# A change to a kernel

A Trainium2 kernel in Tile for eight cores. Each change is traced through the code before it is run; then its result is given, and at the end why.

## The inputs

From the reference program:

~~~python
kernel_name = 'mk_seq_preln_d1_jaxref_r8_37118f'
~~~

The reference program's inputs, by name, type and shape, before any split over the cores:

~~~text
L0_attn_x: bfloat16 [8, 512, 128]
L0_attn_w_q: bfloat16 [128, 1024]
L0_attn_w_kv: bfloat16 [128, 2048]
L0_attn_w_out: bfloat16 [1024, 128]
L0_attn_b_out: bfloat16 [128]
L0_attn_sort_w: bfloat16 [1, 12, 128, 64]
L0_ffn_attn_nw: bfloat16 [128]
L0_ffn_attn_nb: bfloat16 [128]
L0_ffn_wg: bfloat16 [128, 8]
L0_ffn_inter_w: bfloat16 [8, 128, 512]
L0_ffn_inter_b: bfloat16 [8, 512]
L0_ffn_output_w: bfloat16 [8, 512, 128]
L0_ffn_output_b: bfloat16 [8, 128]
L0_ffn_res_inter_w: bfloat16 [128, 512]
L0_ffn_res_inter_b: bfloat16 [512]
L0_ffn_res_output_w: bfloat16 [512, 128]
L0_ffn_res_output_b: bfloat16 [128]
L0_ffn_res_coef: bfloat16 [128, 2]
~~~

## The kernel

This version passes the check below.

~~~python
import numpy as np
import ml_dtypes
from concourse import bass, mybir
DT = mybir.dt
ACT = mybir.ActivationFunctionType
ALU = mybir.AluOpType
AX = mybir.AxisListType
ENG = mybir.EngineType
NEG = -30000.0
ORDER = ((0, 0), (1, 0), (2, 0), (0, 1), (1, 1), (2, 1), (3, 0), (3, 1))
def input_shard_spec():
    return {"L0_attn_x": (("core_a", "core_b", "hbm"), None, None)}
def _consts():
    p = np.arange(128)
    ident = np.eye(128, dtype=np.float32)
    c = np.arange(64)
    u = (p % 32) // 8
    mask_s = np.where(((c[None, :] % 32) // 8) == u[:, None], 0.0, NEG)
    cb = c // 8
    d = cb[None, :] - u[:, None]
    mid = (d >= 0) & (d <= 2) & (c[None, :] < 48)
    first = mid & ~((p[:, None] < 32) & (c[None, :] < 8))
    last = mid & ~((p[:, None] >= 96) & (c[None, :] >= 40))
    ml = [np.where(m, 0.0, NEG) for m in (first, mid, last)]
    tri = (p[:, None] < p[None, :]).astype(np.float32)
    bf = ml_dtypes.bfloat16
    c1 = np.concatenate([ident.astype(bf).view(np.uint16), ident.astype(np.float16).view(np.uint16)], axis=1).view(bf)
    b16 = np.concatenate([-ident, mask_s] + ml + [tri, np.ones((128, 128)), -np.ones((128, 128))], axis=1).astype(bf)
    sel = np.zeros((128, 8, 128), np.float32)
    for e in range(8):
        sel[32 * (e % 4) + e, e, :] = 1.0
    bind = (p[:, None] // 8 == np.arange(16)[None, :]).astype(np.float32)
    rev = np.broadcast_to(8.0 - np.arange(8), (128, 8))
    f32 = np.concatenate([bind, rev, -np.ones((128, 128)), ident], axis=1)
    before = (np.arange(8)[None, :] < np.arange(8)[:, None]).astype(np.float32)
    return c1, b16, sel.reshape(128, 1024).astype(bf), f32.astype(np.float32), before.astype(np.float32)
def kernel(tc, ins, outs):
    nc = tc.nc
    F32, F16, BF = DT.float32, DT.float16, DT.bfloat16
    out = outs[0]
    c1_np, b16_np, sel_np, f32_np, before_np = _consts()
    c1_d = nc.inline_tensor(c1_np, name="c_c1")
    b16_d = nc.inline_tensor(b16_np, name="c_b16")
    sel_d = nc.inline_tensor(sel_np, name="c_sel")
    f32_d = nc.inline_tensor(f32_np, name="c_f32")
    bef_d = nc.inline_tensor(before_np, name="c_bef")
    pid = nc.sync.partition_id()
    with (
        tc.sbuf_pool(name="w", bufs=1) as W,
        tc.sbuf_pool(name="k", bufs=3) as K3,
        tc.psum_pool(name="ps", bufs=4) as PS,
        tc.psum_pool(name="pq", bufs=2) as PQ,
        tc.manual_schedule(engines={ENG.PE, ENG.Activation, ENG.DVE}),
    ):
        mm, act, V = nc.tensor.matmul, nc.scalar.activation, nc.vector
        def psum(shape=(128, 512), dtype=F32):
            return PS.tile(list(shape), dtype, tag="ps", name="ps")
        def pair():
            return PQ.tile([128, 2, 512], F32, tag="pq", name="pq")
        zz = W.tile([128, 512], BF, name="zz")
        V.memset(zz[:], 0.0)
        def warm(dst, n):
            for _ in range(n):
                mm(dst, zz[:, 0:128], zz[:, 0:dst.shape[1]], start=True, stop=True, skip_group_check=True)
        hot = pair()
        warm(hot[:, 0], 7)
        x_sb = W.tile([128, 4, 128], BF, name="x_sb")
        nc.sync.dma_start(x_sb[:], ins["L0_attn_x"][0].rearrange("(t p) d -> p t d", p=128))
        c1 = W.tile([128, 256], BF, name="c1")
        nc.scalar.dma_start(c1[:], c1_d[:, :])
        wq = W.tile([128, 1024], BF, name="wq")
        nc.sync.dma_start(wq[:], ins["L0_attn_w_q"][:, :])
        wk = W.tile([128, 1024], BF, name="wk")
        nc.scalar.dma_start(wk[:], ins["L0_attn_w_kv"][:, 0:1024])
        cf = W.tile([128, f32_np.shape[1]], F32, name="cf")
        nc.sync.dma_start(cf[:], f32_d[:, :])
        nc.scalar.preload_act_table_set("natural_log_exp_and_others")
        sw = W.tile([128, 2, 6, 64], BF, name="sw")
        sw_src = ins["L0_attn_sort_w"][0].rearrange("(q h) (s e) v -> h e s q v", h=2, s=2)
        for s in range(2):
            for h2 in range(2):
                nc.sync.dma_start(sw[h2 * 64:(h2 + 1) * 64, s], sw_src[h2, :, s])
        cb = W.tile([128, b16_np.shape[1]], BF, name="cb")
        nc.sync.dma_start(cb[:], b16_d[:, :])
        wv = W.tile([128, 1024], BF, name="wv")
        nc.sync.dma_start(wv[:], ins["L0_attn_w_kv"][:, 1024:2048])
        wo = W.tile([128, 8, 128], BF, name="wo")
        nc.sync.dma_start(wo[:], ins["L0_attn_w_out"].rearrange("(c p) d -> p c d", p=128))
        wgb = W.tile([128, 10], BF, name="wgb")
        nwb = W.tile([128, 2], BF, name="nwb")
        rbi = W.tile([128, 4], BF, name="rbi")
        bob = W.tile([128, 128], BF, name="bob")
        x32 = W.tile([128, 4, 128], F32, name="x32")
        epsb = W.tile([128, 2], F32, name="epsb")
        nc.gpsimd.memset(epsb[:, 0:1], 1e-5)
        nc.gpsimd.memset(epsb[:, 1:2], 1e-17)
        nc.gpsimd.tensor_copy(x32[:], x_sb[:])
        nc.gpsimd.dma_start(bob[:], ins["L0_attn_b_out"][:].partition_broadcast(128))
        nc.gpsimd.dma_start(wgb[:, 0:8], ins["L0_ffn_wg"][:, :])
        nc.gpsimd.dma_start(wgb[:, 8:10], ins["L0_ffn_res_coef"][:, :])
        nc.gpsimd.dma_start(nwb[:, 0:1], ins["L0_ffn_attn_nw"][:].unsqueeze(1))
        nc.gpsimd.dma_start(nwb[:, 1:2], ins["L0_ffn_attn_nb"][:].unsqueeze(1))
        nc.gpsimd.dma_start(rbi[:], ins["L0_ffn_res_inter_b"].rearrange("(c p) -> p c", p=128))
        bef = W.tile([1, 8], F32, name="bef")
        nc.sync.dma_start(bef[:], bef_d[bass.ds(pid, 1), :])
        wr1 = W.tile([128, 512], BF, name="wr1")
        nc.sync.dma_start(wr1[:], ins["L0_ffn_res_inter_w"][:, :])
        selt = W.tile([128, 8, 128], BF, name="selt")
        nc.sync.dma_start(selt[:], sel_d[:, :].rearrange("p (e m) -> p e m", e=8))
        w1 = W.tile([128, 8, 512], BF, name="w1")
        nc.sync.dma_start(w1[:], ins["L0_ffn_inter_w"].rearrange("e m i -> m e i"))
        b1 = W.tile([128, 512], BF, name="b1")
        b2 = W.tile([128, 128], BF, name="b2")
        w2 = W.tile([128, 4, 8, 128], BF, name="w2")
        w2_src = ins["L0_ffn_output_w"].rearrange("e (c p) d -> p c e d", p=128)
        for c in range(4):
            nc.sync.dma_start(w2[:, c], w2_src[:, c])
        wr2 = W.tile([128, 4, 128], BF, name="wr2")
        nc.sync.dma_start(wr2[:], ins["L0_ffn_res_output_w"].rearrange("(c p) d -> p c d", p=128))
        ident = c1[:, 0:128]
        i16 = c1[:, 128:256].bitcast(F16)
        negid = cb[:, 0:128]
        mask_s = cb[:, 128:192]
        mask_l = [cb[:, 192 + 64 * i:256 + 64 * i] for i in range(3)]
        tri = cb[:, 384:512]
        ones16 = cb[:, 512:640]
        neg16 = cb[:, 640:768]
        bind = cf[:, 0:16]
        rev = cf[:, 16:24]
        neg1 = cf[:, 24:152]
        id32 = cf[:, 152:280]
        XA = W.tile([128, 13312], F16, name="XA")
        xnT = XA[:, 0:544]
        nc.gpsimd.memset(xnT[:, 0:8], 0.0)
        nc.gpsimd.memset(xnT[:, 520:544], 0.0)
        nc.gpsimd.memset(b1[:], 0.0)
        nc.gpsimd.memset(b2[:], 0.0)
        nc.sync.dma_start(b1[0:8], ins["L0_ffn_inter_b"][:, :])
        nc.sync.dma_start(b2[0:8], ins["L0_ffn_output_b"][:, :])
        nc.sync.dma_start(b2[8:9], ins["L0_ffn_res_output_b"][:].unsqueeze(0))
        fT = W.tile([128, 512], BF, name="fT")
        nc.gpsimd.memset(fT[:], 0.0)
        ohb = W.tile([128, 4, 128], BF, name="ohb")
        nc.gpsimd.memset(ohb[:], 0.0)
        nwf = W.tile([128, 2], F32, name="nwf")
        nc.gpsimd.tensor_copy(nwf[:], nwb[:])
        wg32 = W.tile([128, 10], F32, name="wg32")
        nc.gpsimd.tensor_copy(wg32[:], wgb[:])
        rbf = W.tile([128, 4], F32, name="rbf")
        nc.gpsimd.tensor_copy(rbf[:], rbi[:])
        xb32 = W.tile([128, 4, 128], F32, name="xb32")
        nc.gpsimd.tensor_tensor(xb32[:], x32[:], bob[:].unsqueeze(1).broadcast_to([128, 4, 128]), ALU.add)
        st = W.tile([128, 4, 6], F32, name="st")
        mv = W.tile([128, 4, 2], F32, name="mv")
        lnv = W.tile([128, 4], F32, name="lnv")
        rs = W.tile([128, 4], F32, name="rs")
        mr = W.tile([128, 4], F32, name="mr")
        rm2 = W.tile([128, 2, 4], F32, name="rm2")
        rhl = W.tile([128, 2, 2, 4], BF, name="rhl")
        brs = W.tile([128, 4, 4, 16], BF, name="brs")
        xn16 = W.tile([128, 4, 128], F16, name="xn16")
        for t in range(4):
            V.bn_stats(st[:, t], x_sb[:, t])
        for t in range(4):
            V.bn_aggr(mv[:, t], st[:, t])
        act(lnv[:], mv[:, :, 1], ACT.Ln, bias=epsb[:, 0:1])
        act(rs[:], lnv[:], ACT.Exp, scale=-0.5)
        V.tensor_tensor(rm2[:, 1], mv[:, :, 0], rs[:], ALU.mult)
        V.tensor_scalar(xn16[:, 0], x_sb[:, 0], mv[:, 0, 0:1], rs[:, 0:1], ALU.subtract, ALU.mult)
        V.tensor_copy(rm2[:, 0], rs[:])
        V.tensor_scalar(xn16[:, 1], x_sb[:, 1], mv[:, 1, 0:1], rs[:, 1:2], ALU.subtract, ALU.mult)
        V.tensor_copy(rhl[:, 0], rm2[:])
        V.tensor_scalar(xn16[:, 2], x_sb[:, 2], mv[:, 2, 0:1], rs[:, 2:3], ALU.subtract, ALU.mult)
        V.tensor_tensor(rhl[:, 1], rm2[:], rhl[:, 0], ALU.subtract)
        V.tensor_scalar(xn16[:, 3], x_sb[:, 3], mv[:, 3, 0:1], rs[:, 3:4], ALU.subtract, ALU.mult)
        wqT = W.tile([128, 8, 128], BF, name="wqT")
        wkT = W.tile([128, 8, 128], BF, name="wkT")
        ptq = psum((128, 8, 128), BF)
        for j in range(8):
            nc.tensor.transpose(ptq[:, j], wq[:, j * 128:(j + 1) * 128], ident)
        nc.scalar.copy(wqT[:], ptq[:])
        ptk = psum((128, 8, 128), BF)
        for j in range(8):
            nc.tensor.transpose(ptk[:, j], wk[:, j * 128:(j + 1) * 128], ident)
        V.tensor_copy(wkT[:], ptk[:])
        warm(hot[:, 0, 0:256], 1)
        V.tensor_tensor(brs[:], bind.unsqueeze(1).unsqueeze(1).broadcast_to([128, 4, 4, 16]),
                        rhl[:].rearrange("p a k t -> p (a k) t").unsqueeze(3).broadcast_to([128, 4, 4, 16]), ALU.mult)
        ptx = psum((128, 512), F16)
        for t in range(4):
            nc.tensor.transpose(ptx[:, t * 128:(t + 1) * 128], xn16[:, t], i16)
        xTp = W.tile([128, 8, 64], F16, name="xTp")
        nc.scalar.copy(xTp[:], ptx[:].rearrange("p (v t) -> p t v", t=8))
        warm(hot[:, 0, 0:256], 3)
        B32 = W.tile([128, 2, 6, 64], F32, name="B32")
        pb = [psum(), psum()]
        for q in range(6):
            for side, wT in ((0, wqT), (1, wkT)):
                for h2 in range(2):
                    rows = slice(h2 * 64, h2 * 64 + 64)
                    mm(pb[h2][:, q * 64:(q + 1) * 64], wT[rows, q + 2], sw[rows, side, q], start=(side == 0), stop=(side == 1), skip_group_check=True, tile_position=(h2 * 64, 0))
        xbT = W.tile([128, 64], F32, name="xbT")
        pxb = psum()
        for hl in range(2):
            for t in range(4):
                mm(pxb[:, t * 16:(t + 1) * 16], x_sb[:, t], brs[:, 2 * hl, t], start=(hl == 0 and t == 0), stop=False, skip_group_check=True)
        for hl in range(2):
            mm(pxb[:, 0:64], neg16, brs[:, 2 * hl + 1].rearrange("p t b -> p (t b)"), start=False, stop=(hl == 1), skip_group_check=True)
        V.tensor_copy(xnT[:, 8:520], ptx[:])
        V.tensor_copy(xbT[:], pxb[:, 0:64])
        for h2 in range(2):
            nc.scalar.copy(B32[:, h2], pb[h2][:, 0:384].rearrange("p (q v) -> p q v", q=6))
        A = W.tile([128, 16, 128], F16, name="A")
        Aq = A[:, :].rearrange("p (q h) d -> p q h d", h=2)
        def emit_A(g, evs, mid=None):
            pa = [psum(), psum()]
            for j in range(4):
                for h2 in range(2):
                    rows = slice(h2 * 64, h2 * 64 + 64)
                    mm(pa[h2][:, j * 128:(j + 1) * 128], wqT[rows, 4 * g + j], wkT[rows, 4 * g + j], start=True, stop=True,
                       skip_group_check=True, tile_position=(h2 * 64, 0))
            for h2 in range(2):
                if h2 and mid:
                    mid()
                evs[h2](Aq[:, 4 * g:4 * g + 4, h2], pa[h2][:].rearrange("p (j d) -> p j d", j=4))
        warm(hot[:, 0, 0:256], 2)
        emit_A(0, (nc.scalar.copy, nc.scalar.copy))
        pk = []
        for k in range(2):
            pr = psum()
            for h2 in range(2):
                mm(pr[h2 * 64:h2 * 64 + 64, 0:192], xbT[:], B32[:, h2, 3 * k:3 * k + 3].rearrange("p q v -> p (q v)"), start=True, stop=True)
            pk.append(pr[:, 0:192].rearrange("p (q v) -> p q v", q=3))
        rm = [W.tile([128, 3], F32, name=f"rm{k}") for k in range(2)]
        rx = [W.tile([128, 3, 64], F32, name=f"rx{k}") for k in range(2)]
        rr = [W.tile([128, 3], F32, name=f"rr{k}") for k in range(2)]
        R16 = [W.tile([128, 3, 64], F16, name=f"R16{k}") for k in range(2)]
        RT = [W.tile([128, 3, 128], F16, name=f"RT{k}") for k in range(2)]
        G = W.tile([128, 16, 512], F16, name="G")
        def emit_G(k, on_v):
            pg = pair()
            for j in range(2):
                mm(pg[:, j], A[:, 2 * k + j], xnT[:, 8:520], start=True, stop=True)
            sc = 1.0 if k < 2 else 0.125
            if on_v is None:
                act(G[:, 2 * k], pg[:, 0], ACT.Copy, scale=sc)
                V.tensor_scalar(G[:, 2 * k + 1], pg[:, 1], sc, None, ALU.mult)
            elif on_v:
                V.tensor_scalar(G[:, 2 * k:2 * k + 2], pg[:], sc, None, ALU.mult)
            else:
                act(G[:, 2 * k:2 * k + 2], pg[:], ACT.Copy, scale=sc)
        Xv = XA[:, 544:544 + 6144].rearrange("p (h u t) -> p t h u", h=12, t=8)
        def emit_Xr(half, m):
            px = [psum(), psum()]
            for t2 in range(2):
                rows = slice(t2 * 64, t2 * 64 + 64)
                mm(px[t2][:, 0:384], xnP[rows, m], RT[half][rows].rearrange("p q u -> p (q u)"), start=True, stop=True, tile_position=(t2 * 64, 0))
            for t2 in range(2):
                (V.tensor_copy if t2 else nc.scalar.copy)(Xv[:, 2 * m + t2, half * 6:half * 6 + 6], px[t2][:, 0:384].rearrange("p (h u) -> p h u", h=6))
        def emit_RT(k):
            ptr = psum((128, 3, 128), F16)
            for q in range(3):
                for t2 in range(2):
                    nc.tensor.transpose(ptr[t2 * 64:t2 * 64 + 64, q], R16[k][:, q], i16)
            V.tensor_copy(RT[k][:], ptr[:])
        XT = W.tile([128, 4, 12, 128], F16, name="XT")
        def emit_XT(t, k, ev):
            pt = psum((128, 6, 128), F16)
            for j in range(6):
                o = 544 + (6 * k + j) * 512 + t * 128
                nc.tensor.transpose(pt[:, j], XA[:, o:o + 128], i16)
            ev(XT[:, t, 6 * k:6 * k + 6], pt[:])
        xs = W.tile([128, 2, 4, 128], F16, name="xs")
        def emit_xs():
            for s in range(2):
                pt = psum((128, 4, 128), F16)
                for t in range(4):
                    o = 32 * s + t * 128
                    nc.tensor.transpose(pt[:, t], xnT[:, o:o + 128], i16)
                V.tensor_copy(xs[:, s], pt[:])
        wvT = W.tile([128, 8, 128], BF, name="wvT")
        VO = W.tile([128, 16, 128], F16, name="VO")
        VOq = VO[:, :].rearrange("p (q h) d -> p q h d", h=2)
        def emit_wvT():
            pt = psum((128, 8, 128), BF)
            for j in range(8):
                nc.tensor.transpose(pt[:, j], wv[:, j * 128:(j + 1) * 128], ident)
            V.tensor_copy(wvT[:], pt[:])
        def emit_VO(g):
            pa = psum()
            h2, lo = g % 2, (g // 2) * 4
            rows = slice(h2 * 64, h2 * 64 + 64)
            for j in range(4):
                mm(pa[:, j * 128:(j + 1) * 128], wvT[rows, lo + j], wo[rows, lo + j], start=True, stop=True, skip_group_check=True)
            act(VOq[:, lo:lo + 4, h2], pa[:].rearrange("p (j d) -> p j d", j=4), ACT.Copy, scale=64.0)
        def emit_Ra(k):
            V.tensor_reduce(rm[k][:], pk[k], AX.X, ALU.max)
        def emit_Rb(k):
            V.tensor_scalar(rm[k][:], rm[k][:], 0.0, None, ALU.max)
        def emit_Rc(k):
            V.scalar_tensor_tensor(rx[k][:], pk[k], 0.0, rm[k][:].unsqueeze(2).broadcast_to([128, 3, 64]), ALU.max, ALU.subtract)
            act(rx[k][:], rx[k][:], ACT.Exp)
        def emit_R2a(k):
            V.tensor_reduce(rr[k][:], rx[k][:], AX.X, ALU.add)
        def emit_R2b(k):
            V.reciprocal(rr[k][:], rr[k][:])
        def emit_R2c(k):
            V.tensor_tensor(R16[k][:], rx[k][:], rr[k][:].unsqueeze(2).broadcast_to([128, 3, 64]), ALU.mult)
        emit_Ra(0)
        emit_Rb(0)
        emit_Rc(0)
        xnP = W.tile([128, 4, 128], F16, name="xnP")
        ptp = psum((128, 4, 128), F16)
        for m in range(4):
            nc.tensor.transpose(ptp[:, m], xTp[:, 2 * m:2 * m + 2].rearrange("p t v -> p (t v)"), i16)
        nc.scalar.copy(xnP[:], ptp[:])
        emit_G(0, False)
        emit_Ra(1)
        emit_R2a(0)
        emit_Rb(1)
        emit_R2b(0)
        emit_G(1, False)
        emit_R2c(0)
        emit_Rc(1)
        emit_RT(0)
        emit_Xr(0, 0)
        emit_Xr(0, 1)
        emit_G(2, False)
        emit_Xr(0, 2)
        emit_Xr(0, 3)
        pg = [psum(), psum()]
        for j in range(2):
            mm(pg[j][:], A[:, 6 + j], xnT[:, 8:520], start=True, stop=True)
        V.tensor_scalar(G[:, 6], pg[0][:], 0.125, None, ALU.mult)
        act(G[:, 7], pg[1][:], ACT.Copy, scale=0.125)
        emit_A(1, (nc.scalar.copy, nc.scalar.copy))
        x1 = W.tile([128, 4, 128], F32, name="x1")
        psv, Ps, PTs, mxs, o16s, oTs = {}, {}, {}, {}, {}, {}
        pov = {}
        GRP = ((0, 6), (6, 11), (11, 16))
        def emit_S(i):
            t, half = ORDER[i]
            ps = psum()
            pv = ps[:].rearrange("p (h j) -> p h j", h=8)
            psv[i] = pv
            if half == 0:
                ml = mask_l[0 if t == 0 else 2 if t == 3 else 1]
                mm(pv[:, 0:4], ident, ml.unsqueeze(1).broadcast_to([128, 4, 64]), start=True, stop=False, skip_group_check=True)
                mm(pv[:, 4:8], ident, mask_s.unsqueeze(1).broadcast_to([128, 4, 64]), start=False, stop=False, skip_group_check=True)
            else:
                mm(pv, ident, mask_s.unsqueeze(1).broadcast_to([128, 8, 64]), start=True, stop=False, skip_group_check=True)
            for hh in range(8):
                h = half * 8 + hh
                for b in range(4):
                    rows = slice(b * 32, b * 32 + 32)
                    tok = t * 128 + b * 32
                    gl = G[:, h, tok:tok + 32]
                    if h < 4:
                        mm(pv[rows, hh, 0:48], gl, xnT[:, tok:tok + 48], start=False, stop=False, skip_group_check=True)
                    else:
                        d = 536 + (h - 4) * 512
                        keys = XA[:, 8 + tok:8 + tok + 2 * d].rearrange("p (s c) -> p s c", s=2)[:, :, 0:32]
                        mm(pv[rows, hh].rearrange("p (s c) -> p s c", s=2), gl, keys, start=False, stop=False, skip_group_check=True)
        def emit_M(i):
            mxs[i] = K3.tile([128, 8], BF, name="mx")
            V.tensor_reduce(mxs[i][:], psv[i], AX.X, ALU.max)
        def emit_XE(i):
            mm(psv[i], negid, mxs[i][:].unsqueeze(2).broadcast_to([128, 8, 64]), start=False, stop=True, skip_group_check=True)
            Ps[i] = K3.tile([128, 8, 64], F16, name="P")
            act(Ps[i][:], psv[i], ACT.Exp)
        Pn = {}
        sms = {}
        def emit_SUMa(i):
            sm = sms[i] = K3.tile([128, 2, 8], F32, name="sm")
            V.tensor_reduce(sm[:, 0], Ps[i][:], AX.X, ALU.add)
            if i == 7:
                emit_G2(0)
            V.reciprocal(sm[:, 1], sm[:, 0])
        def emit_SUMb(i):
            Pn[i] = K3.tile([128, 8, 64], F16, name="Pn")
            (V if i == 7 else nc.gpsimd).tensor_tensor(Pn[i][:], Ps[i][:], sms[i][:, 1].unsqueeze(2).broadcast_to([128, 8, 64]), ALU.mult)
        def emit_T(i):
            t, half = ORDER[i]
            if half == 0:
                PTs[t] = W.tile([128, 16, 2, 32], F16, name=f"PT{t}")
            V.transpose(PTs[t][:, half * 8:half * 8 + 8].rearrange("p h s q -> p (h s q)"), Pn[i][:].rearrange("p h j -> p (h j)"))
        def emit_AVm(i):
            t, half = ORDER[i]
            PT = PTs[t]
            if i in (5, 7):
                bk = [psum() for _ in range(4)]
            else:
                avs = [pair(), pair()]
                bk = [avs[b // 2][:, b % 2] for b in range(4)]
            B4 = [(b, slice(b * 32, b * 32 + 32)) for b in range(4)]
            def o(b, h0, h1):
                return bk[b][:, h0 * 32:h1 * 32].rearrange("p (h q) -> p h q", q=32)
            if half == 0:
                for s in range(2):
                    for b, rows in B4:
                        mm(o(b, 0, 4), xs[rows, s, t], PT[rows, 0:4, s], start=(s == 0), stop=False, skip_group_check=True, tile_position=(b * 32, 0))
            lo = 4 if half == 0 else 0
            for b, rows in B4:
                mm(o(b, lo, 8), xn16[rows, t], PT[rows, half * 8 + lo:half * 8 + 8, 0], start=(half == 1), stop=False, skip_group_check=True, tile_position=(b * 32, 0))
            for hh in range(lo, 8):
                h = half * 8 + hh
                for b, rows in B4:
                    mm(o(b, hh, hh + 1), XT[rows, t, h - 4], PT[rows, h:h + 1, 1], start=False, stop=(hh == 7), skip_group_check=True, tile_position=(b * 32, 0))
            avt[i] = bk if i in (5, 7) else avs
        avt = {}
        def emit_AVe(i, k, ev):
            t, half = ORDER[i]
            if half == 0 and k == 0:
                oTs[t] = W.tile([128, 16, 4, 32], F16, name=f"oT{t}")
            if i in (5, 7):
                for b in (2 * k, 2 * k + 1) if i == 5 else (k,):
                    ev(oTs[t][:, half * 8:half * 8 + 8, b], avt[i][b][:, 0:256].rearrange("p (h q) -> p h q", q=32))
                return
            dst = oTs[t][:, half * 8:half * 8 + 8, 2 * k:2 * k + 2].rearrange("p h b q -> p b h q")
            src = avt[i][k][:, :, 0:256].rearrange("p b (h q) -> p b h q", q=32)
            ev(dst, src)
        st2 = W.tile([128, 4, 6], F32, name="st2")
        mv2 = W.tile([128, 4, 2], F32, name="mv2")
        l2 = W.tile([128, 4, 2], F32, name="l2")
        rsz = W.tile([128, 4, 2], F32, name="rsz")
        z = W.tile([128, 4, 128], F32, name="z")
        a32 = W.tile([128, 512], F32, name="a32")
        a16 = W.tile([128, 512], BF, name="a16")
        base = W.tile([128, 4, 128], F32, name="base")
        bs = W.tile([128, 4, 2], F32, name="bs")
        lg = W.tile([128, 4, 10], F32, name="lg")
        pws = {}
        def emit_W(t, half, part=(0, 8)):
            if half == 0:
                pws[t] = avt[2 * t + 2][1][:, 1, 256:384] if t in (1, 2) else psum()[:, 0:128]
            for h in range(half * 8 + part[0], half * 8 + part[1]):
                mm(pws[t], oTs[t][:, h].rearrange("p b q -> p (b q)"), VO[:, h], start=(h == 0 and t not in (1, 2)), stop=(h == 15), skip_group_check=True)
        def emit_X1(t):
            V.scalar_tensor_tensor(x1[:, t], pws[t], 1.0 / 64.0, xb32[:, t], ALU.mult, ALU.add)
        def emit_B2(t):
            V.bn_stats(st2[:, t], x1[:, t])
        def emit_G2(t):
            V.bn_aggr(mv2[:, t], st2[:, t])
        def emit_L1(t, n=1):
            act(l2[:, t:t + n, 1], mv2[:, t:t + n, 1], ACT.Ln, bias=epsb[:, 1:2])
            act(rsz[:, t:t + n, 1], l2[:, t:t + n, 1], ACT.Exp, scale=-0.5)
        def emit_Z(t, eng):
            eng.tensor_scalar(z[:, t], x1[:, t], mv2[:, t, 0:1], rsz[:, t, 1:2], ALU.subtract, ALU.mult)
        def emit_rs1():
            act(l2[:, :, 0], mv2[:, :, 1], ACT.Ln, bias=epsb[:, 0:1])
            act(rsz[:, :, 0], l2[:, :, 0], ACT.Exp, scale=-0.5)
            nc.gpsimd.tensor_scalar(bs[:, :, 0], rsz[:, :, 0], -1.0, None, ALU.mult)
            nc.gpsimd.tensor_tensor(bs[:, :, 1], bs[:, :, 0], mv2[:, :, 0], ALU.mult)
            nc.gpsimd.tensor_scalar(bs[:, :, 0], rsz[:, :, 0], 1.0, None, ALU.add)
        def emit_base():
            for t in range(4):
                act(base[:, t], x1[:, t], ACT.Identity, scale=bs[:, t, 0:1], bias=bs[:, t, 1:2])
        pzs = {}
        def emit_ZT2(t0):
            cols = slice(t0 * 128, t0 * 128 + 256)
            pz = pzs[t0] = avt[6][0][:, :, 256:512] if t0 == 0 else psum()[:].rearrange("p (t c) -> p t c", t=2)
            for t in range(2):
                mm(pz[:, t, 0:128], z[:, t0 + t], id32, start=(t0 == 2 and t == 0), stop=True, is_transpose=True, skip_group_check=True)
            act(a32[:, cols].rearrange("p (t c) -> p t c", t=2), pz[:, :, 0:128], ACT.Identity, scale=nwf[:, 0:1], bias=nwf[:, 1:2])
            nc.gpsimd.tensor_copy(a16[:, cols], a32[:, cols])
        def emit_LG2(t0):
            pl = pzs[t0]
            for t in range(2):
                mm(pl[:, t, 128:138], a32[:, (t0 + t) * 128:(t0 + t + 1) * 128], wg32[:], start=False, stop=True, skip_group_check=True)
            nc.scalar.copy(lg[:, t0:t0 + 2], pl[:, :, 128:138])
        SC, VC = nc.scalar.copy, V.tensor_copy
        emit_S(0)
        emit_G(4, False)
        emit_S(1)
        emit_R2a(1)
        emit_M(0)
        emit_R2b(1)
        emit_R2c(1)
        emit_XE(0)
        emit_M(1)
        emit_RT(1)
        emit_G(5, False)
        emit_XE(1)
        emit_SUMa(0)
        emit_SUMb(0)
        emit_Xr(1, 0)
        emit_S(2)
        emit_M(2)
        emit_G(6, False)
        emit_Xr(1, 1)
        emit_XE(2)
        emit_SUMa(1)
        emit_SUMb(1)
        emit_Xr(1, 2)
        emit_xs()
        emit_XT(0, 0, SC)
        emit_T(0)
        emit_G(7, False)
        emit_Xr(1, 3)
        emit_wvT()
        EXTRA = {3: ((emit_XT, 1, 0, SC), (emit_VO, 0)),
                 4: ((emit_XT, 2, 0, VC), (emit_VO, 1)),
                 5: ((emit_XT, 0, 1, SC), (emit_VO, 2)),
                 6: ((emit_XT, 1, 1, VC), (emit_VO, 3)),
                 7: ((emit_XT, 2, 1, VC),)}
        for i in range(3, 8):
            emit_S(i)
            emit_M(i)
            if i > 3:
                emit_XE(i - 1)
            emit_SUMa(i - 1)
            emit_SUMb(i - 1)
            emit_T(i - 2)
            emit_AVm(i - 3)
            if i == 7:
                emit_XE(7)
            for k in range(2):
                emit_AVe(i - 3, k, SC)
            for f, *a in EXTRA[i]:
                f(*a)
            if i == 7:
                emit_W(0, 0)
                emit_W(0, 1)
        m8 = W.tile([128, 4], F32, name="m8")
        m2 = W.tile([128, 4], F32, name="m2")
        s8 = W.tile([128, 4], F32, name="s8")
        s2 = W.tile([128, 4], F32, name="s2")
        r8 = W.tile([128, 4], F32, name="r8")
        ex = W.tile([128, 4, 10], F32, name="ex")
        oh = W.tile([128, 4, 8], F32, name="oh")
        f9 = W.tile([128, 4, 9], F32, name="f9")
        g1 = W.tile([128, 4], F32, name="g1")
        ohT = W.tile([128, 512], BF, name="ohT")
        ae = W.tile([128, 8, 512], BF, name="ae")
        g = W.tile([128, 4, 512], BF, name="g")
        rg = W.tile([128, 4, 512], BF, name="rg")
        ohv = ohb[:].rearrange("p t (r c) -> p t r c", c=32)
        def bc(a, n):
            return a.unsqueeze(2).broadcast_to([128, a.shape[1], n])
        def gate_a(lo, hi, part=None):
            n = hi - lo
            sl = slice(lo, hi)
            if part in (None, 0):
                V.tensor_reduce(m8[:, sl], lg[:, sl, 0:8], AX.X, ALU.max)
            if part in (None, 1):
                V.tensor_tensor(oh[:, sl], lg[:, sl, 0:8], bc(m8[:, sl], 8), ALU.is_equal)
            if part in (None, 2):
                V.tensor_tensor(oh[:, sl], oh[:, sl], rev.unsqueeze(1).broadcast_to([128, n, 8]), ALU.mult)
        def gate_b(lo, hi):
            sl = slice(lo, hi)
            V.tensor_reduce(s8[:, sl], oh[:, sl], AX.X, ALU.max)
        def gate_c(lo, hi):
            n = hi - lo
            sl = slice(lo, hi)
            V.tensor_tensor(ohv[:, sl, :, 0:8], oh[:, sl].unsqueeze(2).broadcast_to([128, n, 4, 8]),
                            s8[:, sl].unsqueeze(2).unsqueeze(3).broadcast_to([128, n, 4, 8]), ALU.is_equal)
        def gate_d(lo, hi):
            pt = psum((128, 512), BF)
            for t in range(lo, hi):
                nc.tensor.transpose(pt[:, t * 128:(t + 1) * 128], ohb[:, t], ident)
            V.tensor_copy(ohT[:, lo * 128:hi * 128], pt[:, lo * 128:hi * 128])
        L = {}
        S2 = {}
        def sel(k, jj):
            cols = slice(k * 256, k * 256 + 256)
            for j in range(2 * jj, 2 * jj + 2):
                S2[k, j] = psum()
            for j in range(2 * jj, 2 * jj + 2):
                rows = slice(j * 32, j * 32 + 32)
                for r in range(2):
                    mm(S2[k, j][:, r * 256:(r + 1) * 256], selt[rows, r * 4 + j], ohT[rows, cols], start=(r == 0), stop=True,
                       tile_position=(j * 32, 0), skip_group_check=True)
        def ae_ev(k, j):
            cols = slice(k * 256, k * 256 + 256)
            aej = ae[:].rearrange("p (r j) c -> p j r c", j=4)[:, j, :, cols]
            V.tensor_tensor(aej, S2[k, j][:].rearrange("p (r c) -> p r c", r=2),
                            a16[:, cols].unsqueeze(1).broadcast_to([128, 2, 256]), ALU.mult)
        def l1_dst(k, c):
            return L[k][:, c // 2, (c % 2) * 256:(c % 2) * 256 + 256]
        def l1_bias(k, cs=range(4)):
            for c in cs:
                mm(l1_dst(k, c), b1[:, c * 128:(c + 1) * 128], ohT[:, k * 256:k * 256 + 256], start=(c % 2 == 0), stop=False, skip_group_check=True)
        def l1(k, j, cs=range(4)):
            for c in cs:
                for e in (j, j + 4):
                    mm(l1_dst(k, c), w1[:, e, c * 128:(c + 1) * 128], ae[:, e, k * 256:k * 256 + 256], start=False, stop=(e == 7), skip_group_check=True)
        def gelu(k):
            for m in range(2):
                act(g[:, 2 * m:2 * m + 2, k * 256:k * 256 + 256], L[k][:, m].rearrange("p (c n) -> p c n", c=2), ACT.Gelu_apprx_tanh)
        q1 = {}
        def r1(c):
            q1[c] = psum()
            mm(q1[c][:], wr1[:, c * 128:(c + 1) * 128], a16[:], start=True, stop=True)
        def r1g(c):
            act(rg[:, c], q1[c][:], ACT.Gelu_apprx_tanh, bias=rbf[:, c:c + 1])
        emit_XT(3, 0, SC)
        emit_XT(3, 1, SC)
        emit_W(1, 0)
        emit_W(1, 1)
        emit_X1(0)
        emit_B2(0)
        emit_AVm(5)
        emit_SUMa(7)
        emit_L1(0)
        emit_Z(0, nc.gpsimd)
        emit_AVe(5, 0, nc.scalar.copy)
        emit_AVe(5, 1, nc.scalar.copy)
        emit_T(6)
        emit_X1(1)
        emit_SUMb(7)
        emit_B2(1)
        emit_AVm(6)
        warm(avt[6][1][:, 1, 256:512], 5)
        emit_G2(1)
        emit_T(7)
        emit_L1(1)
        emit_AVe(6, 0, nc.scalar.copy)
        emit_Z(1, V)
        emit_AVe(6, 1, V.tensor_copy)
        emit_AVm(7)
        emit_AVe(7, 0, nc.scalar.copy)
        emit_ZT2(0)
        emit_AVe(7, 1, nc.scalar.copy)
        emit_AVe(7, 2, V.tensor_copy)
        emit_AVe(7, 3, V.tensor_copy)
        emit_W(2, 0)
        emit_W(2, 1, (0, 4))
        emit_LG2(0)
        emit_W(2, 1, (4, 8))
        emit_W(3, 0)
        emit_W(3, 1)
        gate_a(0, 2, 0)
        gate_a(0, 2, 1)
        emit_X1(2)
        gate_a(0, 2, 2)
        emit_B2(2)
        gate_b(0, 2)
        emit_G2(2)
        emit_L1(2)
        emit_Z(2, nc.gpsimd)
        gate_c(0, 2)
        emit_X1(3)
        for k in range(2):
            L[k] = pair()
        gate_d(0, 2)
        warm(L[1][:, 1, 0:256], 1)
        emit_B2(3)
        sel(0, 0)
        emit_G2(3)
        emit_L1(3)
        l1_bias(0)
        ae_ev(0, 0)
        emit_Z(3, V)
        l1(0, 0, (0, 1))
        emit_ZT2(2)
        ae_ev(0, 1)
        sel(0, 1)
        l1(0, 0, (2, 3))
        emit_LG2(2)
        ae_ev(0, 2)
        gate_a(2, 4)
        nc.gpsimd.tensor_tensor(ex[:, :, 0:8], lg[:, :, 0:8], bc(m8[:], 8), ALU.subtract)
        gate_b(2, 4)
        gate_c(2, 4)
        nc.gpsimd.tensor_copy(oh[:], ohb[:, :, 0:8])
        ae_ev(0, 3)
        l1(0, 1)
        l1(0, 2, (0, 1))
        gate_d(2, 4)
        V.tensor_tensor(m2[:], lg[:, :, 8], lg[:, :, 9], ALU.max)
        nc.gpsimd.tensor_tensor(ex[:, :, 8:10], lg[:, :, 8:10], bc(m2[:], 2), ALU.subtract)
        emit_rs1()
        act(ex[:], ex[:], ACT.Exp)
        pc = psum()
        for t in range(4):
            mm(pc[:, 0:8], ones16, ohb[:, t, 0:8], start=(t == 0), stop=(t == 3))
        cnt = W.tile([1, 8], F32, name="cnt")
        nc.scalar.copy(cnt[:], pc[0:1, 0:8])
        l1(0, 2, (2, 3))
        sel(1, 0)
        ae_ev(1, 0)
        ae_ev(1, 1)
        l1(0, 3)
        sel(1, 1)
        gelu(0)
        ae_ev(1, 2)
        ae_ev(1, 3)
        l1_bias(1)
        plc = psum()
        lv = plc[:, 0:32].rearrange("p (t e) -> p t e", e=8)
        first = True
        for t in range(4):
            for s in range(t):
                mm(lv[:, t], ones16, ohb[:, s, 0:8], start=first, stop=False, skip_group_check=True)
                first = False
            mm(lv[:, t], tri, ohb[:, t, 0:8], start=first, stop=True, skip_group_check=True)
            first = False
        lvs = W.tile([128, 4, 8], F32, name="lvs")
        nc.scalar.copy(lvs[:], lv)
        l1(1, 0)
        r1(0)
        r1(1)
        r1g(0)
        r1g(1)
        l1(1, 1)
        allc = W.tile([1, 8, 8], F32, name="allc")
        with tc.collective(replica_groups=[list(range(8))], shared_outs=[allc[:]], sems=1) as cc:
            (recv,) = cc.sems
            inc = cc.remote_dma_broadcast_einops(allc[:], cnt[:], remote_sem=recv, repeat="R p f -> S p R f")
            cc.wait_inc(recv, inc, acquire=[allc[:]])
        V.tensor_reduce(s8[:], ex[:, :, 0:8], AX.X, ALU.add)
        V.tensor_reduce(s2[:], ex[:, :, 8:10], AX.X, ALU.add)
        V.reciprocal(r8[:], s8[:])
        V.reciprocal(s2[:], s2[:])
        V.tensor_tensor(f9[:, :, 8], ex[:, :, 8], s2[:], ALU.mult)
        V.tensor_tensor(g1[:], ex[:, :, 9], s2[:], ALU.mult)
        V.tensor_tensor(g1[:], g1[:], r8[:], ALU.mult)
        am = W.tile([1, 8, 8], F32, name="am")
        off = W.tile([1, 8], F32, name="off")
        V.tensor_tensor(am[:], allc[:], bef[:].unsqueeze(2).broadcast_to([1, 8, 8]), ALU.mult)
        V.tensor_reduce(off[:], am[:].rearrange("p r e -> p e r"), AX.X, ALU.add, negate=True)
        l1(1, 2)
        r1(2)
        r1(3)
        r1g(2)
        r1g(3)
        poff = psum()
        mm(poff[:, 0:8], neg1[0:1, :], off[:], start=True, stop=True)
        l1(1, 3)
        gelu(1)
        emit_base()
        loc = W.tile([128, 4, 8], F32, name="loc")
        V.tensor_tensor(loc[:], lvs[:], poff[:, 0:8].unsqueeze(1).broadcast_to([128, 4, 8]), ALU.add)
        V.tensor_tensor(loc[:], loc[:], oh[:], ALU.mult)
        V.tensor_reduce(s2[:], loc[:], AX.X, ALU.add)
        V.scalar_tensor_tensor(g1[:], s2[:], 511.5, g1[:], ALU.is_lt, ALU.mult)
        V.tensor_tensor(f9[:, :, 0:8], oh[:], bc(g1[:], 8), ALU.mult)
        py, p2 = {}, {}
        def y(t, mid=None):
            tok = slice(t * 128, t * 128 + 128)
            if t < 3:
                yp = pair()
                py[t] = [yp[:, 0], yp[:, 1], yp]
                order = [(c, eh) for c in range(4) for eh in range(2)]
            else:
                py[t] = [psum()[:], psum()[:]]
                order = [(c, eh) for eh in range(2) for c in range(4)]
            for k, (c, eh) in enumerate(order):
                if k == 6 and mid is not None:
                    mid()
                mm(py[t][eh], g[:, c, tok], w2[:, c, eh * 4:eh * 4 + 4].rearrange("p e d -> p (e d)"), start=(c == 0), stop=(c == 3))
        ym, y2 = {}, {}
        def yr(t):
            tok = slice(t * 128, t * 128 + 128)
            p2[t] = psum()
            for c in range(4):
                mm(p2[t][:, 0:128], rg[:, c, tok], wr2[:, c], start=(c == 0), stop=(c == 3))
            ym[t] = K3.tile([128, 9, 128], BF, name="ym")
            act(ym[t][:, 8], p2[t][:, 0:128], ACT.Copy, scale=f9[:, t, 8:9])
        def yev(t):
            y2[t] = K3.tile([128, 4, 128], BF, name="y2")
            if t < 3:
                V.tensor_tensor(ym[t][:, 0:8], py[t][2][:].rearrange("p k (e d) -> p (k e) d", e=4),
                                f9[:, t, 0:8].unsqueeze(2).broadcast_to([128, 8, 128]), ALU.mult)
                V.tensor_tensor(y2[t][:], ym[t][:, 0:4], ym[t][:, 4:8], ALU.add)
            else:
                for eh in range(2):
                    V.tensor_tensor(ym[t][:, eh * 4:eh * 4 + 4], py[t][eh].rearrange("p (e d) -> p e d", e=4),
                                    f9[:, t, eh * 4:eh * 4 + 4].unsqueeze(2).broadcast_to([128, 4, 128]), ALU.mult)
        fin = [W.tile([128, 128], BF, name=f"fin{t}") for t in range(4)]
        every = [W.tile([128, 8, 128], BF, name=f"every{t}") for t in range(4)]
        def yfin(t):
            tok = slice(t * 128, t * 128 + 128)
            pfin = psum()
            mm(pfin[:, 0:128], fT[:, tok], b2[:], start=True, stop=False)
            mm(pfin[:, 0:128], ident, ym[t][:, 8], start=False, stop=False)
            src = [y2[t][:, e] for e in range(4)] if t < 3 else [ym[t][:, e] for e in range(8)]
            for e, a in enumerate(src):
                mm(pfin[:, 0:128], ident, a, start=False, stop=(e == len(src) - 1))
            return V.tensor_tensor(fin[t][:], pfin[:, 0:128], base[:, t], ALU.add)
        with tc.collective(replica_groups=[list(range(8))], shared_outs=[e[:] for e in every], sems=4) as cc:
            def cast(t):
                inc = cc.remote_dma_broadcast_einops(every[t][:], fin[t][:], remote_sem=cc.sems[t], repeat="R p f -> S p R f")
                cc.wait_inc(cc.sems[t], inc, acquire=[every[t][:]])
            def store(t, after=None):
                st = nc.sync.dma_start(out.rearrange("r (t p) d -> t p r d", p=128)[t], every[t][:])
                if after is not None:
                    tc.add_manual_dep(st.ins, after.ins.name, mybir.DependencyInfo(mybir.DependencyClass.Sync, mybir.DependencyReason.DATA),
                                      reason="store behind the last broadcast")
            def send(t):
                cast(t)
                store(t)
            yr(0)
            y(0)
            pf = psum()
            for t in range(4):
                nc.tensor.transpose(pf[0:9, t * 128:(t + 1) * 128], f9[:, t], id32)
            nc.scalar.copy(fT[0:9, :], pf[0:9, :])
            yev(0)
            yr(1)
            y(1, lambda: yfin(0))
            send(0)
            yev(1)
            yr(2)
            y(2, lambda: yfin(1))
            send(1)
            yev(2)
            yr(3)
            y(3, lambda: yfin(2))
            cast(2)
            yev(3)
            last = yfin(3)
            store(2, last)
            send(3)
~~~

## The check

Each version is built for the chip and then run in the instruction-level simulator with its race detector on. The run must end, and the outputs must be finite and agree with the reference within bounds. A version can fail by a data race, a semaphore race, a deadlock, NaN or inf, wrong values, a read of memory that it has not written, or a refusal by the build. The simulator fills memory that was never written with NaN and refuses most reads of bytes that still belong to an earlier tile. Tile gives a tile its slot at its first write; tiles of one tag take their slots in the order in which the code first writes them, while other ready work may be reordered; a deadlock over slots is found when the kernel is built. The race detector takes semaphore waits and drains, with what follows from them, as order. Queue order serves between TensorE's matmuls and transposes, except in the row-tile case below; on another engine it does not order a compute instruction's write after an earlier compute instruction's read, whatever the distance. It also counts as data races, when nothing orders them, two engines on one PSUM bank and 32-partition quadrant, reads included; two matmuls from different row tiles of one tiling mode into one bank and quadrant; and two Pool instructions in which different Q7 cores both read or both write the same 16 partitions, the cores being counted from each operand's start partition. A wait on an engine's compute instruction covers its earlier compute instructions. Most reads of SBUF or PSUM bytes last written under another tensor's name are refused, padding included.

## Change 1, to the kernel above

~~~diff
--- before.py
+++ after.py
@@ -109,7 +109,7 @@
         nc.sync.dma_start(selt[:], sel_d[:, :].rearrange("p (e m) -> p e m", e=8))
         w1 = W.tile([128, 8, 512], BF, name="w1")
         nc.sync.dma_start(w1[:], ins["L0_ffn_inter_w"].rearrange("e m i -> m e i"))
-        b1 = W.tile([128, 512], BF, name="b1")
+        b1 = W.tile([128, 128], BF, name="b1")
         b2 = W.tile([128, 128], BF, name="b2")
         w2 = W.tile([128, 4, 8, 128], BF, name="w2")
         w2_src = ins["L0_ffn_output_w"].rearrange("e (c p) d -> p c e d", p=128)
@@ -135,7 +135,8 @@
         nc.gpsimd.memset(xnT[:, 520:544], 0.0)
         nc.gpsimd.memset(b1[:], 0.0)
         nc.gpsimd.memset(b2[:], 0.0)
-        nc.sync.dma_start(b1[0:8], ins["L0_ffn_inter_b"][:, :])
+        for c in range(4):
+            nc.sync.dma_start(b1[32 * c:32 * c + 8], ins["L0_ffn_inter_b"][:, c * 128:(c + 1) * 128])
         nc.sync.dma_start(b2[0:8], ins["L0_ffn_output_b"][:, :])
         nc.sync.dma_start(b2[8:9], ins["L0_ffn_res_output_b"][:].unsqueeze(0))
         fT = W.tile([128, 512], BF, name="fT")
@@ -577,9 +578,11 @@
                             a16[:, cols].unsqueeze(1).broadcast_to([128, 2, 256]), ALU.mult)
         def l1_dst(k, c):
             return L[k][:, c // 2, (c % 2) * 256:(c % 2) * 256 + 256]
-        def l1_bias(k, cs=range(4)):
-            for c in cs:
-                mm(l1_dst(k, c), b1[:, c * 128:(c + 1) * 128], ohT[:, k * 256:k * 256 + 256], start=(c % 2 == 0), stop=False, skip_group_check=True)
+        def l1_bias(k):
+            for c in (0, 2, 1, 3):
+                rows = slice(32 * c, 32 * c + 32)
+                mm(l1_dst(k, c), b1[rows], ohT[rows, k * 256:k * 256 + 256], start=(c % 2 == 0), stop=False, tile_position=(32 * c, 0),
+                   skip_group_check=True)
         def l1(k, j, cs=range(4)):
             for c in cs:
                 for e in (j, j + 4):
@@ -590,9 +593,16 @@
         q1 = {}
         def r1(c):
             q1[c] = psum()
-            mm(q1[c][:], wr1[:, c * 128:(c + 1) * 128], a16[:], start=True, stop=True)
+            mm(q1[c][:, 0:256], wr1[:, c * 128:(c + 1) * 128], a16[:, 256:512], start=True, stop=True)
         def r1g(c):
-            act(rg[:, c], q1[c][:], ACT.Gelu_apprx_tanh, bias=rbf[:, c:c + 1])
+            act(rg[:, c, 0:256], rpre[:, c], ACT.Gelu_apprx_tanh, bias=rbf[:, c:c + 1])
+            act(rg[:, c, 256:512], q1[c][:, 0:256], ACT.Gelu_apprx_tanh, bias=rbf[:, c:c + 1])
+        rpre = W.tile([128, 4, 256], F32, name="rpre")
+        def r1a(cs):
+            for c in cs:
+                mm(l1_dst(1, c), wr1[:, c * 128:(c + 1) * 128], a16[:, 0:256], start=(c % 2 == 0), stop=True, skip_group_check=True)
+        def r1a_ev(m):
+            nc.scalar.copy(rpre[:, 2 * m:2 * m + 2], L[1][:, m].rearrange("p (c n) -> p c n", c=2))
         emit_XT(3, 0, SC)
         emit_XT(3, 1, SC)
         emit_W(1, 0)
@@ -624,9 +634,8 @@
         emit_AVe(7, 2, V.tensor_copy)
         emit_AVe(7, 3, V.tensor_copy)
         emit_W(2, 0)
-        emit_W(2, 1, (0, 4))
         emit_LG2(0)
-        emit_W(2, 1, (4, 8))
+        emit_W(2, 1)
         emit_W(3, 0)
         emit_W(3, 1)
         gate_a(0, 2, 0)
@@ -642,13 +651,16 @@
         emit_X1(3)
         for k in range(2):
             L[k] = pair()
+        r1a((0, 1))
         gate_d(0, 2)
-        warm(L[1][:, 1, 0:256], 1)
+        r1a((2, 3))
         emit_B2(3)
         sel(0, 0)
         emit_G2(3)
         emit_L1(3)
         l1_bias(0)
+        r1a_ev(0)
+        r1a_ev(1)
         ae_ev(0, 0)
         emit_Z(3, V)
         l1(0, 0, (0, 1))
@@ -735,6 +747,8 @@
         V.tensor_reduce(s2[:], loc[:], AX.X, ALU.add)
         V.scalar_tensor_tensor(g1[:], s2[:], 511.5, g1[:], ALU.is_lt, ALU.mult)
         V.tensor_tensor(f9[:, :, 0:8], oh[:], bc(g1[:], 8), ALU.mult)
+        f9b = W.tile([128, 4, 9], BF, name="f9b")
+        V.tensor_copy(f9b[:], f9[:])
         py, p2 = {}, {}
         def y(t, mid=None):
             tok = slice(t * 128, t * 128 + 128)
@@ -792,9 +806,9 @@
                 store(t)
             yr(0)
             y(0)
-            pf = psum()
+            pf = psum((128, 512), BF)
             for t in range(4):
-                nc.tensor.transpose(pf[0:9, t * 128:(t + 1) * 128], f9[:, t], id32)
+                nc.tensor.transpose(pf[0:9, t * 128:(t + 1) * 128], f9b[:, t], ident)
             nc.scalar.copy(fT[0:9, :], pf[0:9, :])
             yev(0)
             yr(1)
~~~

### Trace

1. Hunks in order.
 - `b1` shrinks from [128, 512] to [128, 128] BF.
 - `b1` is filled by four DMAs, at partitions `32*c` to `32*c+7`, one 128-column chunk each.
 - `l1_bias` becomes four K=32 matmuls with `tile_position=(32 * c, 0)`, in the order 0, 2, 1, 3, into the two banks of `L[k]` (tag "pq").
 - `r1` computes only tokens 256..511; `r1g` reads `rpre` and `q1`. `rpre` is new, [128, 4, 256] F32. `r1a` writes `L[1]`, and `r1a_ev` copies it out on ScalarE.
 - `emit_W(2, 1)` becomes whole, after `emit_LG2(0)`.
 - `r1a` calls surround `gate_d(0, 2)` and replace a `warm`; `r1a_ev` follows `l1_bias(0)`.
 - `f9b` (BF copy of `f9`) feeds the final transposes, with `pf` now BF.

2. `b1` bytes. `nc.gpsimd.memset(b1[:], 0.0)` writes all 128 partitions, then each DMA writes 8 rows: c=0 rows 0..7, c=1 rows 32..39, c=3 rows 96..103. The source slice is [8, 128], matching the destination. Tile orders memset, DMA and matmul by their overlap. Rows 8..31 of each group stay zero. No unwritten byte is read.

3. `ohT` as the other operand. Does group c hold the one-hot? `ohv` splits 128 columns into 4 by 32, and `gate_c` writes 0:8 of each of the four. After the transpose, partition 32r+e carries expert e for every r; the rest comes from the zero memset of `ohb`. So `ohT[rows]` at 32c is a full copy, and `b1[rows].T @ ohT[rows]` is bias chunk c. Values are right in exact arithmetic.

4. Accumulation flags in `l1_bias`. `l1_dst(k, c)` is bank `c // 2`, columns `(c % 2) * 256` onward. Order 0, 2, 1, 3: c=0 starts bank 0, c=2 starts bank 1, c=1 and c=3 do not start. Each start clears its bank before the second chunk, which then overwrites on clear bits. The flags would give the right sums if the writes land in order.

5. Do the writes land in order? For k=0 the four are:
 - c=0: rows 0..31, position (0, 0), bank 0, columns 0..255;
 - c=2: rows 64..95, position (64, 0), bank 1, columns 0..255;
 - c=1: rows 32..63, position (32, 0), bank 0, columns 256..511;
 - c=3: rows 96..127, position (96, 0), bank 1, columns 256..511.
 Each lhsT is [32, 128], so each output covers 128 partitions: all four quadrants. Thus c=0 and c=1 are two row tiles of the same mode (32 rows by 128 columns) writing one bank in the same quadrants, and likewise c=2 and c=3. The Trainium skill's PSUM page says that different row tiles may not access one bank at the same time and that software must synchronise them. It measured error 1004 or wrong sums from this, disjoint columns giving no shelter because the unit is bank × quadrant.

6. Is there an order between c=0 and c=1? Only c=2 stands between, itself a row tile and free to run beside both. All four read `b1` and the same columns of `ohT`, so c=1 has no new dependence on another engine whose wait could cover c=0. Tile gives two TensorE instructions queue order only, and the check's text excludes queue order across row tiles. Nothing orders the pair. Spacing by one matmul is not a wait.

7. Comparison with the other row-tiled code. `emit_AVm` sends row tile b to `bk[b]`, one bank per b. `sel` allocates `S2[k, j]` per j, and its two matmuls r=0, 1 share one row tile. `emit_Xr` uses `px[t2]`, and the sort projection uses `pb[h2]`, one bank per row tile. `l1_bias` after the change is the one place where two row tiles meet in a bank. The old form used all 128 rows, so it had no row tiles.

8. `r1a` and its slot. Tag "pq" has two slots. Was `L[1]` already first-written ahead of `L[0]`? Yes, by the removed `warm(L[1][:, 1, 0:256], 1)`. Before it come `avt[6][0]`, last read by the copy in `emit_LG2(0)`, and `avt[6][1]`, last read by `emit_X1(2)` as `pws[2]`. Both readers precede `r1a` in the code and need nothing from it. No slot cycle appears.

9. `r1a` data. `a16[:, 0:256]` is written by `nc.gpsimd.tensor_copy` in `emit_ZT2(0)`, earlier. c=0 starts bank 0, c=1 lands on cleared bits; c=2, 3 do the same in bank 1. These use all 128 rows, so queue order serves. `r1a_ev` copies both banks; `l1_bias(1)` rewrites them later, and Tile makes that write wait for ScalarE's read. `rpre` is fully written before `r1g(0)`. `r1g` covers columns 0:256 and 256:512 of `rg`, so `yr` reads nothing stale.

10. Moved `emit_W(2, 1)`. It accumulates to `pws[2]` in `avt[6][1]`; `emit_LG2(0)` writes `avt[6][0]`. Different banks, and `emit_X1(2)` still follows. This closes.

11. `f9b`. `V.tensor_copy(f9b[:], f9[:])` stands after the last write of `f9`. The transposes are BF in, BF out, with BF `ident`; each innermost run has 128 elements, an even length, as the Trainium skill requires for 2-byte transposes. `fT` is BF already, so rounding is the same.

12. Space, per partition with 32-byte rounding. Input, weight and constant tiles through `wr2` come to 38400; `XA` brings 65024; through `xn16` 71072; through `A` 83616; `rm` to `RT` 87584; `G` 103968; `XT` 116256; `xs`, `wvT`, `VO`, `xnP`, `x1` 127520; `PT` and `oT` 152096; the norm tiles 159648; gate tiles, `ohT`, `ae`, `g`, `rg` 177696; `cnt`, `lvs`, `allc`, `am`, `off`, `loc`, `f9b`, `rpre` 182720; `fin` and `every` 191936; K3 three times 5472 gives 208352. Against about 212,800 usable, about 4,400 bytes remain. It fits.

13. Weighing. The memory, slots, flags and values of the other hunks close. Steps 5 and 6 do not: in `l1_bias(0)`, row tiles 0 and 32 write bank 0, and 64 and 96 bank 1, over the same quadrants with no wait. This is present on every schedule and repeats in `l1_bias(1)`. The forecast is a data race on a PSUM bank, reported at the first bias group.

Verdict before the run: it fails with a data race (chance of passing: 5 in 100).

### Result

The version failed with a data race.

~~~text
concourse.bass_interp.WorkerRaceCondition: Worker process crashed during simulation: 1 (exit code 1), 2 (exit code 1), 3 (exit code 1), 4 (exit code 1), 5 (exit code 1), 6 (exit code 1), 7 (exit code 1), 8 (exit code 1)
Worker 1 raised bass_rust.PsumBankConflict: PSUM bank conflict (core 0): PE WRITE(pq_1373) and the earlier PE WRITE(pq_1373) both use PSUM bank 6, partitions 0-31, and nothing orders them: the earlier instruction is PE instruction #1654 and engine PE is only synchronized with PE instructions through #1640. PSUM collision: two Tensor Engine matmuls from different row tiles (stationary operands at SBUF partitions 0 and 32, tiling mode 32x128) write the same PSUM bank quadrant (partitions 0-127 and 0-127) without ordering. The PE array runs different row tiles of one tiling mode concurrently; on  [cut]
Prior Instruction I-1393 :  PE Matmult out=[dt.float32@pq_1373_set:[[1024, 128], [1, 256]]] in=[dt.bfloat16@ohT_1138_set:[[512, 32], [1, 256]], dt.bfloat16@b1_165_set:[[128, 32], [1, 128]]] start_tensor_calc=True stop_tensor_calc=False tile_size=(32, 128) tile_position=(0, 0) ldweights=False  layer=timed_kernel
Current Instruction I-1395 :  PE Matmult out=[dt.float32@pq_1373_set+256:[[1024, 128], [1, 256]]] in=[dt.bfloat16@ohT_1138_set+16384:[[512, 32], [1, 256]], dt.bfloat16@b1_165_set+4096:[[128, 32], [1, 128]]] start_tensor_calc=False stop_tensor_calc=False tile_size=(32, 128) tile_position=(32, 0) ldweights=False  layer=timed_kernel
Prior Instruction Traceback:
File "kernel.py", line 661, in kernel
l1_bias(0)
File "kernel.py", line 584, in l1_bias
mm(l1_dst(k, c), b1[rows], ohT[rows, k * 256:k * 256 + 256], start=(c % 2 == 0), stop=False, tile_position=(32 * c, 0),
~~~

## Trying a fix

Steps 5 and 6 found this fault. I-1393 is chunk 0 at tile_position (0, 0), I-1395 chunk 1 at (32, 0). Both write `pq_1373`, bank 6, and PE is synchronized only through #1640. Chunks sharing a bank need one row tile; chunks 2 and 3 repeat the slip.

~~~diff
--- before.py
+++ after.py
@@ -110,5 +110,5 @@
         w1 = W.tile([128, 8, 512], BF, name="w1")
         nc.sync.dma_start(w1[:], ins["L0_ffn_inter_w"].rearrange("e m i -> m e i"))
-        b1 = W.tile([128, 128], BF, name="b1")
+        b1 = W.tile([128, 256], BF, name="b1")
         b2 = W.tile([128, 128], BF, name="b2")
         w2 = W.tile([128, 4, 8, 128], BF, name="w2")
@@ -136,6 +136,6 @@
         nc.gpsimd.memset(b1[:], 0.0)
         nc.gpsimd.memset(b2[:], 0.0)
-        for c in range(4):
-            nc.sync.dma_start(b1[32 * c:32 * c + 8], ins["L0_ffn_inter_b"][:, c * 128:(c + 1) * 128])
+        for m in range(2):
+            nc.sync.dma_start(b1[32 * m:32 * m + 8], ins["L0_ffn_inter_b"][:, m * 256:(m + 1) * 256])
         nc.sync.dma_start(b2[0:8], ins["L0_ffn_output_b"][:, :])
         nc.sync.dma_start(b2[8:9], ins["L0_ffn_res_output_b"][:].unsqueeze(0))
@@ -581,6 +581,7 @@
         def l1_bias(k):
             for c in (0, 2, 1, 3):
-                rows = slice(32 * c, 32 * c + 32)
-                mm(l1_dst(k, c), b1[rows], ohT[rows, k * 256:k * 256 + 256], start=(c % 2 == 0), stop=False, tile_position=(32 * c, 0),
+                m, lo = c // 2, (c % 2) * 128
+                rows = slice(32 * m, 32 * m + 32)
+                mm(l1_dst(k, c), b1[rows, lo:lo + 128], ohT[rows, k * 256:k * 256 + 256], start=(c % 2 == 0), stop=False, tile_position=(32 * m, 0),
                    skip_group_check=True)
         def l1(k, j, cs=range(4)):
~~~

Chunks 0 and 1 now use row tile 0 in one bank, chunks 2 and 3 row tile 32 in the other, so queue order serves inside each bank. `ohT` carries the one-hot in both row groups. `b1` grows by 256 bytes per partition, leaving about 4,200 by step 12's count. The full-height matmuls of `l1` follow the row tiles as `warm` follows `emit_AVm(6)`. The remaining risk is a fault in the later hunks. Chance of passing: 90 in 100.

The patched version passed the check.

The pass confirms that one row tile per bank orders the bias writes, and shows no second fault in the later hunks, none of which was tested alone; the patched version was not run on a chip. This cures the fault. It gives up two of four row tiles and a third of the saving in `b1`: 256 of 768 bytes per partition. "Chunks sharing a bank need one row tile" is too strict: full-height matmuls or a real wait would also serve. No other place needs mending.

## Why change 1 failed

The deciding rule is in the Trainium skill's PSUM page and in the message: different row tiles of one tiling mode may not write one bank and quadrant without order. Disjoint columns do not help. Before the change, every bias matmul used all 128 rows of `b1` and `ohT`, so queue order served for two chunks in one bank.

A chip would be harmed too: that page measured error 1004 for this pairing at four or more columns per matmul, and these write 256.

The trace in hindsight. The forecast was right. Steps 5 and 6 decided it, and both hold. Step 7 rightly finds one bank per row tile in `emit_AVm`, `sel` and `emit_Xr`. The byte sums of step 12 put about 4,400 bytes of about 212,800 free. The patched version keeps `rpre`, `r1a`, the moved `emit_W(2, 1)` and `f9b`, so its pass settles the doubts of steps 8 to 11 for the check. Space is settled as well: `b1` is 256 bytes per partition larger there and it still built.

To carry over. When a full-row matmul is split into row tiles with `tile_position`, list the bank and quadrants each tile writes: two row tiles of one tiling mode sharing a bank and quadrant need separate banks or quadrants, or a wait or an explicit drain between them, whatever columns they use. Otherwise give all the matmuls of that tiling mode in one bank the same row tile.
